# A change to a kernel

A Trainium2 kernel in raw Bass. Each change is traced through the code before it is run; then its result is given, and at the end why.

## The kernel

This version passes the check below. Parts that the changes do not touch are left out, as marked.

~~~python
from contextlib import ExitStack
import concourse.bass as bass
from concourse import mybir
F32 = mybir.dt.float32
F16 = mybir.dt.float16
BF16 = mybir.dt.bfloat16
I32 = mybir.dt.int32
ALU = mybir.AluOpType
ACT = mybir.ActivationFunctionType
AX = mybir.AxisListType
ABSMAX = bass.bass_isa.ReduceOp.absmax
ds = bass.ds
P = 128
# ... lines 14 to 16 left out
QMAX = 127.0
TABLE_UP = 64.0
WEIGHT_UP = 32.0
# ... lines 20 to 22 left out
def language_tower(nc, x, table, lev_emb, prec_emb, scale_w, freq_adj, comb_w, proj, wqkvT, woT, b_out,
                   gamma, beta, w1T, b1, w2T, b2, clip_x, clip_down, w_gate, w_up, w_down,
                   freqs, columns, op_rows, identity, out):
    B, S = x.shape
    V, D = table.shape
    H, HD, F = proj.shape
    I = w_gate.shape[0]
    NT = S // P
    DC = D // P
    NS = freqs.shape[0]
    HALF = D // 2
    PAIRS = H // 2
    PD = 2 * HD
    HV = HD + 1
    HC = w1T.shape[1] // P
    IC = (I + P - 1) // P
    IF = I // P
    IR = I - IF * P
    BT = 2 * S
    NB = B * S // BT
    BK = BT // P
# ... lines 44 to 46 left out
    K1 = 3 * PD + 1
    with ExitStack() as ctx:
# ... lines 49 to 51 left out
        def sem(name):
            if name not in names:
                names[name] = ctx.enter_context(nc.semaphore(name))
            return names[name]
        def after(eng, name, count):
            if not (isinstance(count, int) and count <= 0):
                eng.wait_ge(sem(name), count)
# ... lines 59 to 72 left out
        work = sb("work", [P, NB * PW], F32)
        room = {"work": 0, "h": 0, "x": 0, "hw": 0}
        def carve(where, shape, dt, parts=P):
            base = {"work": work, "h": h_all, "x": x_all, "hw": hid_w}[where]
            n = 1
            for v in shape:
                n *= v
            words = n if dt in (F32, I32) else (n + 1) // 2
            at = room[where]
            room[where] = at + words
            assert room[where] <= base.shape[1], (where, room[where])
            ap = base[0:parts, at:at + words]
            if dt != F32:
                ap = ap.bitcast(dt)
            if len(shape) == 2:
                ap = ap.rearrange("p (a b) -> p a b", a=shape[0])
            if len(shape) == 3:
                ap = ap.rearrange("p (a b c) -> p a b c", a=shape[0], b=shape[1])
            if len(shape) == 4:
                ap = ap.rearrange("p (a b c d) -> p a b c d", a=shape[0], b=shape[1], c=shape[2])
            return ap
        cols = sb("cols", [P, 8], F32)
        ident = sb("ident", [P, P], F32)
        identb = sb("identb", [P, P], BF16)
        small = sb("small", [P, 64], F32)
# ... lines 98 to 100 left out
        wqkv_hl = sb("wqkv_hl", [P, 2, DC, 3 * D], F16)
        wo_hl = sb("wo_hl", [P, 2, DC, D], F16)
        hid_w = sb("hid_w", [P, DC * HC * P + HC * D], F32)
        pstack = sb("pstack", [K1, PAIRS, P], F16)
        bout_r = sb("bout_r", [P, D], F32)
        gamma_r = sb("gamma_r", [P, D], F32)
        beta_r = sb("beta_r", [P, D], F32)
        b2_r = sb("b2_r", [P, D], F32)
        b1_c = sb("b1_c", [P, HC], F32)
        wgT = sb("wgT", [P, DC, IC * P], BF16)
        wuT = sb("wuT", [P, DC, IC * P], BF16)
        wdT = sb("wdT", [P, IC, D], BF16)
        swg = sb("swg", [P, IC], F32)
        swu = sb("swu", [P, IC], F32)
        swd = sb("swd", [P, DC], F32)
        swd_r = sb("swd_r", [P, D], F32)
# ... lines 117 to 122 left out
        psum = [ctx.enter_context(nc.psum_tensor(f"bank{i}", [P, 1024 if i < 4 else 512], F32)) for i in
                (0, 2, 4, 5, 6, 7)]
        bank2 = [psum[0], psum[1]]
        bank1 = psum[2:6]
# ... lines 127 to 132 left out
        w1_hl = carve("hw", [2, DC, HC * P], F16)
        w2_hl = carve("hw", [2, HC, D], F16)
# ... lines 135 to 140 left out
        fr = carve("x", [NS, HALF], F32)
        fadj = carve("x", [HALF], F32)
# ... lines 143 to 168 stand in the diff
        onehot = carve("work", [2, S], F16)
        x1r = [carve("work", [NT, D], F32) for _ in range(2)]
# ... lines 171 to 178 left out
        stack = [carve("work", [2, PAIRS, S], F16, K1) for _ in range(2)]
        v_hl = [[carve("work", [NT, H, HV], F16) for _ in range(2)] for _ in range(2)]
        feat = [carve("work", [4, S], F32) for _ in range(4)]
        kf = [carve("work", [NT, PAIRS * P], F16) for _ in range(2)]
        qf = [carve("work", [PAIRS, S], F16) for _ in range(2)]
        kv_hl = [carve("work", [PAIRS, 2 * HV], F16) for _ in range(2)]
        den = sb("den", [P, 2, H], F32)
        zinv = sb("zinv", [P, 2, H], F32)
# ... lines 187 to 192 stand in the diff
        x2T = [[carve("work", [DC, S], F16) for _ in range(2)] for _ in range(2)]
        hid = [carve("work", [4, S], F32) for _ in range(2)]
# ... lines 195 to 200 stand in the diff
        xqT = [carve("hw", [DC * BT], BF16) for _ in range(2)]
        silu = wqkv_hl[:, :, :, :].rearrange("p h c n -> p (h c n)").bitcast(F32).rearrange("p (i n) -> p i n", n=BT)
        SILUS = silu.shape[1]
        room["x"] = 0
        room["hw"] = 0
# ... lines 206 to 211 stand in the diff
        def rows(ap, n=NT):
            return ap.unsqueeze(1).to_broadcast([P, n, D])
        def gated_banks(i):
            full = [bank2[0][:, 0:512], bank2[0][:, 512:1024], bank2[1][:, 0:512], bank2[1][:, 512:1024],
# ... lines 216 to 219 left out
        def _(sp):
            def load(dst, src, name):
                sp.dma_start(dst, src).then_inc(sem(name), 16)
# ... lines 223 to 233 left out
            sp.wait_ge(sem("tab_zero"), 1)
# ... lines 235 to 238 left out
            sp.wait_ge(sem("lev_ready"), 1)
            sp.dma_start(lev_dram, lev_i[:, :]).then_inc(sem("lev_out"), 16)
            sp.wait_ge(sem("proj_zero"), 1)
            pv = proj.rearrange("(a two) d f -> two d a f", two=2)
# ... lines 243 to 248 stand in the diff
                    after(sp, "onehot", 2 * s - 2)
                    row = ds(s, 1)
                    sp.dma_start(tokb[:, u, 0, :], x[row, :].to_broadcast([P, S])).then_inc(sem(f"tok_in{u}"), 16)
                    sp.dma_start(tokb[0:LV, u, 1, :], x[row, :].to_broadcast([LV, S])).then_inc(sem(f"tok_in{u}"), 16)
                    sp.dma_start(tokb[LV:P, u, 1, :], lev_dram[row, :].to_broadcast([P - LV, S])
# ... lines 254 to 259 stand in the diff
                    after(sp, f"stack_in{w}", landed(s - 2, w, 3))
                    sp.dma_start(qk_dram[w].rearrange("h a (c j) p n -> (j p) (h a c) n", c=DC),
# ... lines 262 to 270 left out
            sp.wait_ge(sem("x2"), B)
            def hidden_dma(t, u):
                if live(t, B):
# ... lines 274 to 279 stand in the diff
                sp.dma_start(out_v[ds(t, 1)].squeeze(0), o_sb[u]).then_inc(sem(f"out_stored{u}"), 16)
            steps(sp, NB, 2, 3, store_dma)
            for u in range(2):
                sp.wait_ge(sem(f"out_stored{u}"), 8 * NB)
        @block.tensor
        def _(pe):
            def split_mm(dst, lhs, rhs, first, last, name=None):
                for n, (a, b) in enumerate(((0, 0), (0, 1), (1, 0))):
                    mm = pe.matmul(dst, lhs[a], rhs[b], start=first and n == 0, stop=last and n == 2)
                return mm
# ... lines 290 to 317 stand in the diff
                    if back < 0:
                        back += len(JOBS)
# ... lines 320 to 329 left out
            def attention_pe(t, u):
                w = (u + 1) % 2
                s = t - 1
                if live(s, B):
                    dst = job_bank(t, u, "x1T")
                    after(pe, "x1", NT * s + NT)
                    for c in range(DC):
                        for k in range(NT):
                            mm = pe.transpose(dst[:, c * S + k * P:c * S + (k + 1) * P],
                                              x1r[w][:, k, c * P:(c + 1) * P], ident[:, :])
                    mm.then_inc(sem("x1T_mm"), 1)
                s = t
                if live(s, B):
                    dst = job_bank(t, u, "embed")
                    after(pe, "onehot", 2 * s + 2)
                    for k in range(NT):
                        for n, (c, hl) in enumerate(((0, 0), (0, 1), (1, 0), (1, 1))):
                            pe.matmul(dst[:, k * D:(k + 1) * D], onehot[:, c, k * P:(k + 1) * P],
                                      tab_hl[:, hl, c, :], start=(n == 0), stop=False)
                        for hl in range(2):
# ... lines 350 to 355 stand in the diff
                    for k in range(NT):
                        after(pe, "qfeat", 2 * s - 1 + k)
                        for g in range(PAIRS):
                            mm = pe.matmul(bank2[k][:, g * P:(g + 1) * P], stack[u][:, 1, g, k * P:(k + 1) * P],
                                           pstack[:, g, :], start=True, stop=True)
                        mm.then_inc(sem("kfeat_mm"), 1)
                s = t - 3
                if live(s, B):
# ... lines 364 to 366 left out
                    for k in range(NT):
                        dst = job_bank(t, u, f"attn{k}")
                        for g in range(PAIRS):
                            mm = split_mm(dst[:, g * 2 * HV:(g + 1) * 2 * HV],
# ... lines 371 to 374 left out
                if live(s, B):
                    after(pe, "x1T_lo", s + 1)
                    for n, name in ((0, "q"), (1, "k")):
                        dst = job_bank(t, u, name)
# ... lines 379 to 434 left out
            def hidden_pe(t, u):
                w = (u + 1) % 2
                s = t - 1
                if live(s, B):
                    after(pe, "x2T_lo", s + 1)
                    for q in range(HC // 2):
                        after(pe, "gelu", HC * s - HC + 2 * q + 2)
                        for m in range(2):
                            i = 2 * q + m
                            dst = bank2[q // 2][:, (i % 4) * S:(i % 4 + 1) * S]
                            for c in range(DC):
                                mm = split_mm(dst, [w1_hl[:, hl, c, i * P:(i + 1) * P] for hl in range(2)],
# ... lines 447 to 449 left out
                if live(s, B):
                    after(pe, f"x2_in{u}", landed(s, u, 1))
                    after(pe, "x2T_lo", s - 1)
                    for c in range(DC):
                        for k in range(NT):
                            mm = pe.transpose(bank1[u][:, c * S + k * P:c * S + (k + 1) * P],
                                              x2r[u][:, k, c * P:(c + 1) * P], ident[:, :])
                    mm.then_inc(sem("x2T_mm"), 1)
                s = t - 2
                if live(s, B):
                    after(pe, "hid_lo", 2 * s + 2)
                    after(pe, "y2", s - 1)
                    for k in range(NT):
                        for c in range(HC):
                            mm = split_mm(bank1[2 + u][:, k * D:(k + 1) * D],
                                          [hid_hl[u][hl][:, c, k * P:(k + 1) * P] for hl in range(2)],
# ... lines 466 to 472 stand in the diff
                for i in range(IC):
                    if i == IC // 2 and live(t, NB):
                        after(pe, "xq", t + 1)
                        after(pe, "xqT", t - 1)
                        dst = bank1[2 + u][:, :].bitcast(BF16)
                        for c in range(DC):
                            for k in range(BK):
                                mm = pe.transpose(dst[:, c * BT + k * P:c * BT + (k + 1) * P],
                                                  xqb[:, k * D + c * P:k * D + (c + 1) * P], identb[:, :])
                        mm.then_inc(sem("xqT_mm"), 1)
                    if live(s, NB):
# ... lines 484 to 487 left out
                        for dst, wT in ((gate, wgT), (up, wuT)):
                            for half in range(2 if i == IF else 1):
                                o = dst[0:P, 0:BT] if i < IF else dst[half * IR:(half + 1) * IR, 0:BT // 2]
                                for c in range(DC):
# ... lines 492 to 494 left out
                                    mm = pe.matmul(o, lhs, rhs, start=(c == 0), stop=(c == DC - 1))
# ... lines 496 to 498 left out
            def down_pe(t, u):
                s = t
                if live(s, NB):
                    after(pe, "pq", s + 1)
                    after(pe, "o_mul", 2 * s - 2)
                    for k in range(BK):
                        half = k // (BK // 2)
                        for i in range(IC):
# ... lines 507 to 512 left out
                            mm = pe.matmul(bank2[u][:, k * D:(k + 1) * D], lhs, rhs, start=(i == 0), stop=(i == IC - 1))
                    mm.then_inc(sem("down2_mm"), 1)
            steps(pe, NB, 2, 3, down_pe)
        @block.scalar
        def _(act):
            A = nc.scalar.activation
# ... lines 519 to 530 stand in the diff
            act.wait_ge(sem("tab64"), 1)
# ... lines 532 to 547 stand in the diff
                    after(act, "kfeat", 2 * s + k + 1)
                    after(act, "kv_mm", s)
                    A(kf[0][:, k, :], feat[k].rearrange("p a n -> p (a n)"), ACT.Copy).then_inc(sem("kf_hi"), 1)
# ... lines 551 to 555 left out
                def query_high(k):
                    after(act, "qfeat", 2 * s + k + 1)
                    after(act, "attn_mm", 2 * s)
                    A(qf[0][:, 4 * k:4 * k + 4, :], feat[2 + k], ACT.Copy).then_inc(sem("qf_hi"), 1)
# ... lines 560 to 623 left out
                if live(s, B):
                    act.wait_ge(sem("setup_done"), 1)
# ... lines 626 to 628 left out
                    for k in range(NT):
                        A(x1r[u][:, k, :], h_all[:, ds(t * (NT * D) + k * D, D)], ACT.Identity,
                          scale=rstd[:, 0, k:k + 1], bias=nmr[:, 0, k:k + 1]).then_inc(sem("x1"), 1)
# ... lines 632 to 635 left out
                if live(s, B):
                    after(act, "kv_mm", s + 1)
                    kvb = bank_of(u, "kv")[:, 0:PAIRS * 2 * HV].rearrange("p (g d) -> p g d", g=PAIRS)
                    for e in range(2):
# ... lines 640 to 645 stand in the diff
                w = (u + 1) % 2
                s = t - 1
                if live(s, B):
                    for c in range(HC):
# ... lines 650 to 653 left out
                        A(hid[k][:, g, :], bank2[k][:, g * S:(g + 1) * S], ACT.Gelu, scale=1.0 / WEIGHT_UP,
                          bias=b1_c[:, c:c + 1]).then_inc(sem("gelu"), 1)
                        if g == 3:
                            after(act, "gelu", HC * s + c + 1)
                            after(act, "down_mm", s - 1)
                            A(hid_hl[w][0][:, 4 * k:4 * k + 4, :], hid[k], ACT.Copy).then_inc(sem("hid_hi"), 1)
                s = t
                if live(s, B):
                    after(act, "x2T_mm", s + 1)
                    after(act, "up_mm", HC // 2 * s - HC // 2)
# ... lines 664 to 669 stand in the diff
                if live(t, NB):
                    after(act, "xq_sub", t)
                    A(x3s, x_all[:, ds(t * (BK * D), BK * D)], ACT.Identity,
                      scale=qs[:, 4:5], bias=cols[:, 6:7]).then_inc(sem("x3s"), 1)
                for i in range(IC):
                    if i == IC // 2 and live(t, NB):
                        after(act, "xqT_mm", t + 1)
                        after(act, "gated_mm", IC * t - IC)
                        A(xqT[u], bank1[2 + u][:, :].bitcast(BF16), ACT.Copy).then_inc(sem("xqT"), 1)
# ... lines 679 to 694 left out
        def _(dve):
            chain = [0]
            def link(ins):
                chain[0] += 1
                ins.then_inc(sem("dve_chain"), 1)
                dve.wait_ge(sem("dve_chain"), chain[0])
            def named(ins, name):
                marks[name] = marks.get(name, 0) + 1
                ins.then_inc(sem(name), 1)
                dve.wait_ge(sem(name), marks[name])
            marks = {}
            TS, TT, STT = dve.tensor_scalar, dve.tensor_tensor, dve.scalar_tensor_tensor
# ... lines 707 to 722 left out
            link(dve.tensor_reduce(small[:, MX:MX + 2], wv, AX.X, ALU.max))
            link(TS(small[:, CLIP:CLIP + 2], small[:, CLIP:CLIP + 2], -1.0, None, ALU.mult))
            named(TT(wv, wv, small[:, MX:MX + 2].unsqueeze(2).to_broadcast([P, 2, 5]), ALU.subtract), "softmax_in")
# ... lines 726 to 753 stand in the diff
            link(TS(raw_tab[:, 1, :], raw_tab[:, 1, :], small[:, KB:KB + 1], None, ALU.mult))
# ... lines 755 to 771 stand in the diff
            link(TS(pos_tab, sc[:, :, 0, :], small[:, COEF:COEF + 1], None, ALU.mult))
            for k in range(1, NS):
                ins = STT(out=pos_tab, in0=sc[:, :, k, :], scalar=small[:, COEF + k:COEF + k + 1],
                          in1=pos_tab, op0=ALU.mult, op1=ALU.add)
                if k < NS - 1:
                    link(ins)
# ... lines 778 to 817 stand in the diff
                    after(dve, "embed_mm", s)
                    for c in range(2):
                        TS(onehot[:, c, :], tokb[:, u, c, :], cols[:, 2 + c:3 + c], None, ALU.is_equal
                           ).then_inc(sem("onehot"), 1)
            def features(k, slot, exp_name, name, s):
                after(dve, exp_name, 2 * s + k + 1)
                f = feat[slot + k].rearrange("p a n -> p (a n)")
                STT(out=f, in0=f, scalar=1.0, in1=bank2[k][:, :], op0=ALU.min, op1=ALU.max).then_inc(sem(name), 1)
            def attention_dve(t, u):
                w = (u + 1) % 2
                s = t - 4
                if live(s, B):
                    after(dve, "y", s + 1)
                    for k in range(NT):
                        ins = dve.bn_stats(stats[:, 1, k, :], y[:, k, :])
                    ins.then_inc(sem("bn2"), 1)
# ... lines 834 to 841 left out
                    dve.wait_ge(sem("setup_done"), 1)
# ... lines 843 to 848 left out
                    dve.wait_ge(sem("setup_done"), 1)
# ... lines 850 to 862 left out
                    dve.wait_ge(sem("setup_done"), 1)
# ... lines 864 to 935 left out
                if live(s, B):
                    after(dve, "qf_hi", 2 * s + 1)
                    after(dve, "attn_mm", 2 * s)
                    TT(qf[1][:, 0:4, :], feat[2], qf[0][:, 0:4, :], ALU.subtract).then_inc(sem("qf_lo0"), 1)
                s = t - 3
                if live(s, B):
# ... lines 942 to 944 left out
                    STT(out=y.rearrange("p k d -> p (k d)"), in0=bank_of(u, "out")[:, :], scalar=1.0 / WEIGHT_UP,
                        in1=xrr[w].rearrange("p k d -> p (k d)"), op0=ALU.mult, op1=ALU.add).then_inc(sem("y"), 1)
                s = t - 2
                if live(s, B):
                    after(dve, "kv_hi", 2 * s + 2)
                    kvb = bank_of(u, "kv")[:, 0:PAIRS * 2 * HV].rearrange("p (g d) -> p g d", g=PAIRS)
                    for e in range(2):
                        r, d = slice(e * F, (e + 1) * F), slice(e * HV, (e + 1) * HV)
# ... lines 953 to 963 stand in the diff
                w = (u + 1) % 2
                s = t - 1
# ... lines 966 to 972 left out
                if live(s, B):
                    after(dve, "x2T_hi", s + 1)
                    after(dve, "up_mm", HC // 2 * s - HC // 2)
                    TT(x2T[u][1], bank1[u][:, :].rearrange("p (c n) -> p c n", c=DC), x2T[u][0], ALU.subtract
                       ).then_inc(sem("x2T_lo"), 1)
# ... lines 978 to 984 left out
                        in1=base, op0=ALU.mult, op1=ALU.add).then_inc(sem("y2"), 1)
# ... lines 986 to 989 left out
                    dve.wait_ge(sem("setup_done"), 1)
# ... lines 991 to 1004 left out
                if live(s, B):
# ... lines 1006 to 1009 left out
                    dve.wait_ge(sem("setup_done"), 1)
                    after(dve, "h1", s + 1)
                    for k in range(NT):
                        ins = dve.bn_stats(stats[:, 1, k, :], h_all[:, ds(s * (NT * D) + k * D, D)])
                    ins.then_inc(sem("bn4"), 1)
                    dve.wait_ge(sem("setup_done"), 1)
                    after(dve, "bn4", s + 1)
                    for k in range(NT):
                        ins = dve.bn_aggr(mv[:, 1, k, :], stats[:, 1, k, :])
                    ins.then_inc(sem("ag4"), 1)
                    after(dve, "ag4", s + 1)
                    TS(veps[:, 1, :], mv[:, 1, :, 1], EPS_LN, None, ALU.add).then_inc(sem("veps4"), 1)
# ... lines 1022 to 1025 left out
                    for k in range(NT):
                        TS(x_all[:, ds(s * (NT * D) + k * D, D)], h_all[:, ds(s * (NT * D) + k * D, D)],
                           rstd[:, 1, k:k + 1], nmr[:, 1, k:k + 1], ALU.mult, ALU.add).then_inc(sem("x3"), 1)
# ... lines 1029 to 1034 stand in the diff
            dve.wait_ge(sem("amax"), B)
            link_reduce = dve.tensor_reduce(qs[:, 0:1], amax[:, :], AX.X, ALU.max)
            named(link_reduce, "amax_all")
# ... lines 1038 to 1046 left out
            def gated_dve(t, u):
                s = t - 1
                for i in range(IC):
                    if i == 1 and live(t, NB):
                        after(dve, "x3s", t + 1)
                        after(dve, "xqT_mm", t)
                        TS(xqb, x3s, -ROUND, QMAX, ALU.add, ALU.min).then_inc(sem("xq_sub"), 1)
                    if i == 2 and live(t, NB):
                        after(dve, "xq_sub", t + 1)
                        TS(xqb, xqb, -QMAX - 1.0, None, ALU.max).then_inc(sem("xq"), 1)
# ... lines 1057 to 1064 left out
                if live(s, NB):
                    largest(s, IC - 1)
            steps(dve, NB + 1, 2, 3, gated_dve)
            dve.wait_ge(sem("pmax"), NB * IC)
# ... lines 1069 to 1074 stand in the diff
                s = t
                if live(s, NB):
                    after(dve, "pr", s + 1)
                    after(dve, "down2_mm", s - 1)
                    TS(pq[u], pr[u], -ROUND, QMAX, ALU.add, ALU.min).then_inc(sem("pq_sub"), 1)
                    after(dve, "pq_sub", s + 1)
                    TS(pq[u], pq[u], -QMAX - 1.0, None, ALU.max).then_inc(sem("pq"), 1)
                s, w = t - 1, (u + 1) % 2
                if live(s, NB):
                    after(dve, "down2_mm", s + 1)
                    after(dve, f"out_stored{w}", landed(s - 2, w, 1))
                    for half in range(2):
                        TT(o_sb[w][:, 2 * half:2 * half + 2, :], bank2[w][:, 512 * half:512 * half + 512].rearrange(
                            "p (k d) -> p k d", k=2), rows(orow[:, :]), ALU.mult).then_inc(sem("o_mul"), 1)
# ... lines 1089 to 1110 stand in the diff
                after(pool, f"veps{n}", s + 1)
                pool.tensor_tensor(rstd[:, (n - 1) % 2, :], veps[:, (n - 1) % 2, :], mhalf[:, :], ALU.pow
                                   ).then_inc(sem(f"rstd{n}"), 1)
            def attention_pool(t, u):
# ... lines 1115 to 1130 left out
                if live(s, B):
                    after(pool, "yn", NT * s + NT)
                    pool.tensor_tensor(y, y, rows(gamma_r[:, :]), ALU.mult).then_inc(sem("x2_mul"), 1)
                s = t - 4
                if live(s, B):
                    after(pool, "x2_mul", s + 1)
                    pool.tensor_tensor(x_all[:, ds(s * (NT * D), NT * D)].rearrange("p (k d) -> p k d", d=D), y,
                                       rows(beta_r[:, :]), ALU.add).then_inc(sem("x2"), 1)
# ... lines 1139 to 1145 left out
                if live(s, B):
                    after(pool, "x1", NT * s + NT)
                    after(pool, "y", s - 1)
# ... lines 1149 to 1154 stand in the diff
                    after(pool, f"x2_in{u}", landed(s, u, 1))
                    after(pool, "y2", s - 1)
                    pool.tensor_tensor(x2b[u], x2r[u], rows(b2_r[:, :]), ALU.add).then_inc(sem("x2b"), 1)
                s = t - 2
                if live(s, B):
# ... lines 1160 to 1162 left out
                    pool.tensor_tensor(h1[u], y2, rows(gamma_r[:, :]), ALU.mult).then_inc(sem("h1_gamma"), 1)
                    after(pool, "h1_gamma", s + 1)
                    pool.tensor_tensor(h1[u], h1[u], rows(beta_r[:, :]), ALU.add).then_inc(sem("h1_beta"), 1)
# ... lines 1166 to 1190 left out
    D, V = L0_tok_symbol_table.shape[1], L0_tok_symbol_table.shape[0]
# ... lines 1192 to 1207 left out
    ins = {
        "x": a(x), "table": a(L0_tok_symbol_table), "lev_emb": a(L0_tok_level_emb), "prec_emb": a(L0_tok_prec_emb),
        "scale_w": a(L0_tok_scale_weights), "freq_adj": a(L0_tok_freq_adjust), "comb_w": a(L0_tok_comb_weights),
        "proj": a(L0_attn_proj), "wqkvT": a(L0_attn_w_qkv, True), "woT": a(L0_attn_w_out, True),
        "b_out": a(L0_attn_b_out), "gamma": a(L0_attn_gamma), "beta": a(L0_attn_beta), "w1T": a(L0_attn_w1, True),
        "b1": a(np.asarray(L0_attn_b1).reshape(-1, P), True), "w2T": a(L0_attn_w2, True), "b2": a(L0_attn_b2), "clip_x": a(L0_ffn_clip_x),
# ... lines 1214 to 1222 left out
~~~

## The check

Each version is built for the chip and then run in the instruction-level simulator with its race detector on. The run must end, and the outputs must be finite and agree with the reference within bounds. A version can fail by a data race, a semaphore race, a deadlock, NaN or inf, wrong values, a read of memory that it has not written, or a refusal by the build. The simulator fills memory that was never written with NaN and refuses most reads of bytes that still belong to an earlier tile.

## Change 1, to the kernel above

~~~diff
--- before.py
+++ after.py
@@ -143,26 +143,17 @@
         arg = carve("x", [NT, NS * HALF], F32)
         turns = carve("x", [NT, NS * HALF], F32)
         pos_tab = carve("x", [NT, D], F32)
-        sc = carve("work", [NT, NS, D], F32)
-        raw_tab = carve("work", [2, D], F32)
         prec_raw = sb("prec_raw", [8, D], F32)
         op_sb = sb("op_sb", [8, P], F32)
-        prec_s = carve("work", [D], F32)
-        w_qkv_raw = carve("work", [DC, 3 * D], F32)
-        w_o_raw = carve("work", [DC, D], F32)
-        p_raw = carve("work", [PAIRS, P], F32, K1 - 1)
-        ones_mat = carve("work", [P], F32)
-        diag = carve("work", [DC, P], F32)
-        w1_raw = carve("h", [DC, HC * P], F32)
-        w2_raw = carve("h", [HC, D], F32)
-        wg_raw = carve("h", [IC, D], F32)
-        wu_raw = carve("h", [IC, D], F32)
-        wd_raw = carve("work", [DC, I], F32)
-        wq_b = carve("work", [IC, D], BF16)
-        wu_b = carve("work", [IC, D], BF16)
-        wd_b = carve("work", [DC, I], BF16)
+        room["x"] = B // 2 * NT * D
+        w1_raw = carve("x", [DC, HC * P], F32)
+        w2_raw = carve("x", [HC, D], F32)
+        room["h"] = 4 * NT * D
+        sc = carve("h", [NT, NS, D], F32)
+        w_qkv_raw = carve("h", [DC, 3 * D], F32)
+        w_o_raw = carve("h", [DC, D], F32)
+        p_raw = carve("h", [PAIRS, P], F32, K1 - 1)
         inv_w = sb("inv_w", [P, 16], F32)
-        room["work"] = 0
         SW, CW, CLIP, MX, SUM, COEF = 0, 5, 10, 12, 14, 20
         KSYM, KLEV, KPRE, SIG, KB = 26, 27, 28, 30, 32
         tokb = sb("tokb", [P, 2, 2, S], I32)
@@ -187,6 +178,8 @@
         an = carve("work", [NT, D], F32)
         aT = [carve("work", [DC, S], F16) for _ in range(2)]
         y = carve("work", [NT, D], F32)
+        raw_tab = carve("work", [2, D], F32)
+        prec_s = carve("work", [D], F32)
         room["work"] = 0
         x2r = [carve("work", [NT, D], F32) for _ in range(2)]
         x2b = [carve("work", [NT, D], F32) for _ in range(3)]
@@ -195,6 +188,14 @@
         hid_hl = [[carve("work", [HC, S], F16) for _ in range(2)] for _ in range(2)]
         y2 = carve("work", [NT, D], F32)
         h1 = [carve("work", [NT, D], F32) for _ in range(2)]
+        wg_raw = carve("work", [IC, D], F32)
+        wu_raw = carve("work", [IC, D], F32)
+        wd_raw = carve("work", [DC, I], F32)
+        wq_b = carve("work", [IC, D], BF16)
+        wu_b = carve("work", [IC, D], BF16)
+        wd_b = carve("work", [DC, I], BF16)
+        ones_mat = carve("work", [P], F32)
+        diag = carve("work", [DC, P], F32)
         room["hw"] = 0
         x3s = carve("hw", [BK * D], F32)
         xqb = carve("hw", [BK * D], BF16)
@@ -206,6 +207,7 @@
         pr = [carve("x", [PW], F32), carve("hw", [PW], F32)]
         pq = [carve("x", [PW], BF16) for _ in range(2)]
         o_sb = [carve("x", [BK, D], F32) for _ in range(2)]
+        CONST_PARTS = 9
         lev_dram = nc.dram_tensor("lev_dram", (B, S), I32).ap()
         qk_dram = nc.dram_tensor("qk_dram", (2, 2, 2, PAIRS, PD, S), F16).ap()
         out_v = out.rearrange("(n c) (t p) d -> n p (c t) d", p=P, c=BT // S)
@@ -243,6 +245,10 @@
             for r in range(3):
                 for e in range(2):
                     load(p_raw[r * PD + e * HD:r * PD + (e + 1) * HD, :, e * F:(e + 1) * F], pv[e], "proj_in")
+            load(w_o_raw, woT.rearrange("(c p) n -> p c n", p=P), "wo_in")
+            for dst, src in ((bout_r, b_out), (gamma_r, gamma), (beta_r, beta), (b2_r, b2)):
+                load(dst[:, :], src.unsqueeze(0).to_broadcast([P, D]), "bias_in")
+            load(b1_c[:, :], b1, "bias_in")
             sp.wait_ge(sem("lev_out"), 16)
             def token_dma(s, u):
                 if live(s, B):
@@ -254,6 +260,10 @@
                                  ).then_inc(sem(f"tok_in{u}"), 16)
             def attention_dma(t, u):
                 token_dma(t + 1, (u + 1) % 2)
+                if isinstance(t, int) and t == 0:
+                    sp.wait_ge(sem("setup_done"), 1)
+                    load(w1_raw, w1T.rearrange("(c p) n -> p c n", p=P), "hidden_in")
+                    load(w2_raw, w2T.rearrange("(c p) n -> p c n", p=P), "hidden_in")
                 s, w = t - 1, (u + 1) % 2
                 if live(s, B):
                     after(sp, "k_lo", s + 1)
@@ -274,6 +284,12 @@
                     after(sp, "x2T_mm", t - 1)
                     after(sp, "x2b", t - 1)
                     sp.dma_start(x2r[u], x_all[:, ds(t * (NT * D), NT * D)]).then_inc(sem(f"x2_in{u}"), 16)
+                if isinstance(t, int) and t == 1:
+                    for dst, src in ((wg_raw, w_gate), (wu_raw, w_up)):
+                        load(dst[:, 0:IF, :], src[0:IF * P, :].rearrange("(c p) n -> p c n", p=P), "gated_in")
+                        for half in range(2):
+                            load(dst[half * IR:(half + 1) * IR, IF, :], src[IF * P:I, :], "gated_in")
+                    load(wd_raw, w_down.rearrange("(c p) n -> p c n", p=P), "gated_in")
             steps(sp, B + 2, 4, 6, hidden_dma)
             def store_dma(t, u):
                 after(sp, "out_ready", t + 1)
@@ -290,28 +306,8 @@
             pe.wait_ge(sem("tab_in"), 80)
             pe.matmul(bank1[0][:, 0:D], op_sb[0:7, :], prec_raw[0:7, :], start=True, stop=True
                       ).then_inc(sem("prec_mm"), 1)
-            pe.wait_ge(sem("identb"), 1)
-            for w, (src, name) in enumerate(((wq_b, "wg_quant"), (wu_b, "wu_quant"))):
-                pe.wait_ge(sem(name), 1)
-                for c in range(DC):
-                    dst = bank2[w][:, 512 * c:512 * c + 384].bitcast(BF16)
-                    for i in range(IC):
-                        mm = pe.transpose(dst[:, i * P:(i + 1) * P], src[:, i, c * P:(c + 1) * P], identb[:, :])
-                mm.then_inc(sem("wguT_mm"), 1)
-            pe.wait_ge(sem("wd_quant"), 1)
-            for i in range(IC + 1):
-                dst = bank1[1 + i // 4][:, 128 * (i % 4):128 * (i % 4) + 128].bitcast(BF16)
-                lo, n = (i * P, P) if i < IF else ((I - IR, IR) if i == IF else (I - P, P))
-                for c in range(DC):
-                    mm = pe.transpose(dst[0:n, c * P:(c + 1) * P], wd_b[:, c, lo:lo + n], identb[:, :])
-            mm.then_inc(sem("wdT_mm"), 1)
-            pe.wait_ge(sem("diag"), 1)
-            pe.wait_ge(sem("ones_ready"), 1)
-            mm = pe.matmul(bank1[3][:, 0:D], ones_mat, diag.rearrange("p c n -> p (c n)"), start=True, stop=True)
-            mm.then_inc(sem("swd_mm"), 1)
-            pe.wait_ge(sem("weights_ready"), 1)
-            pe.wait_ge(sem("act_setup"), 1)
             pe.wait_ge(sem("setup_done"), 1)
+            pe.wait_ge(sem("const_parts"), CONST_PARTS)
             def job_bank(t, u, name):
                 back, step = JOB_NAMES.index(name) - 4, t
                 while True:
@@ -350,6 +346,8 @@
                             mm = pe.matmul(dst[:, k * D:(k + 1) * D], identh[:, :], pos_hl[:, hl, k, :],
                                            start=False, stop=(hl == 1))
                     mm.then_inc(sem("embed_mm"), 1)
+                if isinstance(t, int) and t in (1, 2, 3):
+                    pe.wait_ge(sem("weights_lo"), t)
                 s = t - 2
                 if live(s, B):
                     after(pe, f"stack_in{u}", landed(s, u, 3))
@@ -466,7 +464,31 @@
                                           [w2_hl[:, hl, c, :] for hl in range(2)], c == 0, c == HC - 1)
                     mm.then_inc(sem("down_mm"), 1)
             pe.wait_ge(sem("x2"), B)
+            pe.wait_ge(sem("weights_lo"), 5)
             steps(pe, B + 2, 4, 6, hidden_pe)
+            pe.wait_ge(sem("weights_int"), 1)
+            for w, src in enumerate((wq_b, wu_b)):
+                pe.wait_ge(sem("weights_int"), w + 2)
+                after(pe, "gelu", HC * B)
+                for c in range(DC):
+                    dst = bank2[w][:, 512 * c:512 * c + 384].bitcast(BF16)
+                    for i in range(IC):
+                        mm = pe.transpose(dst[:, i * P:(i + 1) * P], src[:, i, c * P:(c + 1) * P], identb[:, :])
+                mm.then_inc(sem("wguT_mm"), 1)
+            pe.wait_ge(sem("weights_int"), 4)
+            after(pe, "x2T_lo", B)
+            after(pe, "y2", B)
+            for i in range(IC + 1):
+                dst = bank1[1 + i // 4][:, 128 * (i % 4):128 * (i % 4) + 128].bitcast(BF16)
+                lo, n = (i * P, P) if i < IF else ((I - IR, IR) if i == IF else (I - P, P))
+                for c in range(DC):
+                    mm = pe.transpose(dst[0:n, c * P:(c + 1) * P], wd_b[:, c, lo:lo + n], identb[:, :])
+            mm.then_inc(sem("wdT_mm"), 1)
+            pe.wait_ge(sem("weights_int"), 5)
+            pe.wait_ge(sem("ones_ready"), 1)
+            mm = pe.matmul(bank1[3][:, 0:D], ones_mat, diag.rearrange("p c n -> p (c n)"), start=True, stop=True)
+            mm.then_inc(sem("swd_mm"), 1)
+            pe.wait_ge(sem("act_weights"), 1)
             pe.wait_ge(sem("scale_ready"), 1)
             def gated_pe(t, u):
                 s, w = t - 1, (u + 1) % 2
@@ -519,12 +541,13 @@
             act.wait_ge(sem("softmax_in"), 1)
             A(small[:, SW:SW + 12], small[:, SW:SW + 12], ACT.Exp).then_inc(sem("softmax_exp"), 1)
             act.wait_ge(sem("wqkv_in"), 16)
-            A(wqkv_hl[:, 0], w_qkv_raw, ACT.Copy, scale=WEIGHT_UP).then_inc(sem("wqkv_hi"), 1)
+            A(wqkv_hl[:, 0], w_qkv_raw, ACT.Copy, scale=WEIGHT_UP).then_inc(sem("weights_hi"), 1)
             act.wait_ge(sem("wo_in"), 16)
-            A(wo_hl[:, 0], w_o_raw, ACT.Copy, scale=WEIGHT_UP).then_inc(sem("wo_hi"), 1)
+            A(wo_hl[:, 0], w_o_raw, ACT.Copy, scale=WEIGHT_UP).then_inc(sem("weights_hi"), 1)
             act.wait_ge(sem("sin_arg"), 1)
             scv = sc.rearrange("p t s (h e) -> p t (s h) e", e=2)
             A(scv[:, :, :, 0], arg, ACT.Sin).then_inc(sem("sines"), 1)
+            A(turns, arg, ACT.Abs).then_inc(sem("cos_arg"), 1)
             act.wait_ge(sem("cos_arg"), 1)
             act.wait_ge(sem("sines"), 1)
             A(scv[:, :, :, 1], turns, ACT.Sin, scale=-1.0, bias=cols[:, 4:5]).then_inc(sem("sines"), 1)
@@ -532,16 +555,7 @@
             A(tab_hl[:, 0], raw_tab, ACT.Copy).then_inc(sem("tab_hi"), 1)
             act.wait_ge(sem("pos_sum"), 1)
             A(pos_hl[:, 0], pos_tab, ACT.Copy).then_inc(sem("pos_hi"), 1)
-            act.wait_ge(sem("w1_in"), 16)
-            A(w1_hl[:, 0], w1_raw, ACT.Copy, scale=WEIGHT_UP).then_inc(sem("w1_hi"), 1)
-            act.wait_ge(sem("w2_in"), 16)
-            A(w2_hl[:, 0], w2_raw, ACT.Copy, scale=WEIGHT_UP).then_inc(sem("w2_hi"), 1)
-            for w, dst in enumerate((wgT, wuT)):
-                act.wait_ge(sem("wguT_mm"), w + 1)
-                for c in range(DC):
-                    ins = A(dst[:, c, :], bank2[w][:, 512 * c:512 * c + 384].bitcast(BF16), ACT.Copy)
-            ins.then_inc(sem("act_setup"), 1)
-            act.wait_ge(sem("setup_done"), 1)
+            act.wait_ge(sem("const_parts"), CONST_PARTS)
             def attention_act(t, u):
                 w = (u + 1) % 2
                 def key_high(k):
@@ -640,6 +654,10 @@
                         A(kv_hl[0][e * F:(e + 1) * F, :, e * HV:(e + 1) * HV],
                           kvb[e * F:(e + 1) * F, :, e * HV:(e + 1) * HV],
                           ACT.Copy, scale=KV_DOWN).then_inc(sem("kv_hi"), 1)
+                if isinstance(t, int) and t == 1:
+                    act.wait_ge(sem("hidden_in"), 32)
+                    for hl, raw in ((w1_hl, w1_raw), (w2_hl, w2_raw)):
+                        A(hl[:, 0], raw, ACT.Copy, scale=WEIGHT_UP).then_inc(sem("weights_hi"), 1)
             steps(act, B + 4, 5, 5, attention_act)
             act.wait_ge(sem("x2"), B)
             def hidden_act(t, u):
@@ -664,6 +682,18 @@
                     A(x2T[u][0], bank1[u][:, :].rearrange("p (c n) -> p c n", c=DC), ACT.Copy
                       ).then_inc(sem("x2T_hi"), 1)
             steps(act, B + 2, 4, 6, hidden_act)
+            for w, dst in enumerate((wgT, wuT)):
+                act.wait_ge(sem("wguT_mm"), w + 1)
+                for c in range(DC):
+                    A(dst[:, c, :], bank2[w][:, 512 * c:512 * c + 384].bitcast(BF16), ACT.Copy)
+            act.wait_ge(sem("wdT_mm"), 1)
+            A(wdT[:, 0:3, :].rearrange("p i d -> p (i d)"), bank1[1][:, 0:384].bitcast(BF16), ACT.Copy)
+            A(wdT[:, 3, :], bank1[1][:, 384:512].bitcast(BF16), ACT.Copy)
+            A(wdT[:, 4, :], bank1[2][:, 0:128].bitcast(BF16), ACT.Copy)
+            A(wdT[0:IR, 5, :], bank1[2][0:IR, 128:256].bitcast(BF16), ACT.Copy)
+            A(wdT[IR:P, 5, :], bank1[2][IR:P, 256:384].bitcast(BF16), ACT.Copy)
+            act.wait_ge(sem("swd_mm"), 1)
+            A(swd_r[:, :], bank1[3][:, 0:D], ACT.Copy).then_inc(sem("act_weights"), 1)
             act.wait_ge(sem("scale_ready"), 1)
             def gated_act(t, u):
                 s = t - 1
@@ -726,28 +756,28 @@
             link(TT(fr[:, NS - 1, :], fr[:, NS - 1, :], fadj, ALU.mult))
             frv = fr.rearrange("p s h -> p (s h)")
             for k in range(NT):
-                link(TS(arg[:, k, :], frv, cols[:, k:k + 1], None, ALU.mult))
+                ins = TS(arg[:, k, :], frv, cols[:, k:k + 1], None, ALU.mult)
+            link(ins)
             link(TS(turns, arg, 1.0 / (2.0 * PI), ROUND, ALU.mult, ALU.add))
             link(TS(turns, turns, -ROUND, None, ALU.add))
             for part in TWO_PI:
                 link(STT(out=arg, in0=turns, scalar=-part, in1=arg, op0=ALU.mult, op1=ALU.add))
             named(TS(arg, arg, PI, -PI, ALU.min, ALU.max), "sin_arg")
-            named(STT(out=turns, in0=arg, scalar=-1.0, in1=arg, op0=ALU.mult, op1=ALU.max), "cos_arg")
             dve.wait_ge(sem("softmax_exp"), 1)
             link(dve.tensor_reduce(small[:, SUM:SUM + 2], wv, AX.X, ALU.add))
             link(dve.reciprocal(small[:, SUM:SUM + 2], small[:, SUM:SUM + 2]))
             link(TT(wv, wv, small[:, SUM:SUM + 2].unsqueeze(2).to_broadcast([P, 2, 5]), ALU.mult))
-            link(TS(small[:, COEF:COEF + 5], small[:, SW:SW + 5], small[:, CW + 3:CW + 4], 0.1 * TABLE_UP, ALU.mult, ALU.mult))
-            link(TS(small[:, COEF + 5:COEF + 6], small[:, CW:CW + 1], TABLE_UP, None, ALU.mult))
-            link(TS(small[:, KSYM:KSYM + 1], small[:, CW + 4:CW + 5], TABLE_UP, None, ALU.mult))
-            link(TS(small[:, KLEV:KLEV + 1], small[:, CW + 2:CW + 3], 0.15 * TABLE_UP, None, ALU.mult))
-            link(TS(small[:, KPRE:KPRE + 1], small[:, CW + 1:CW + 2], 0.2 * TABLE_UP, None, ALU.mult))
-            link(TS(small[:, KB:KB + 1], cols[:, 7:8], small[:, KLEV:KLEV + 1], None, ALU.mult))
-            link(TS(small[:, KB + 1:KB + 2], cols[:, 7:8], -1.0, 1.0, ALU.mult, ALU.add))
+            TS(small[:, COEF:COEF + 5], small[:, SW:SW + 5], small[:, CW + 3:CW + 4], 0.1 * TABLE_UP, ALU.mult, ALU.mult)
+            TS(small[:, COEF + 5:COEF + 6], small[:, CW:CW + 1], TABLE_UP, None, ALU.mult)
+            TS(small[:, KSYM:KSYM + 1], small[:, CW + 4:CW + 5], TABLE_UP, None, ALU.mult)
+            TS(small[:, KLEV:KLEV + 1], small[:, CW + 2:CW + 3], 0.15 * TABLE_UP, None, ALU.mult)
+            TS(small[:, KPRE:KPRE + 1], small[:, CW + 1:CW + 2], 0.2 * TABLE_UP, None, ALU.mult)
+            TS(small[:, KB + 1:KB + 2], cols[:, 7:8], -1.0, 1.0, ALU.mult, ALU.add)
+            link(TS(small[:, SIG:SIG + 2], small[:, CLIP:CLIP + 2], 1.0, QMAX, ALU.add, ALU.mult))
+            TS(small[:, KB:KB + 1], cols[:, 7:8], small[:, KLEV:KLEV + 1], None, ALU.mult)
+            link(dve.reciprocal(small[:, SIG:SIG + 2], small[:, SIG:SIG + 2]))
             link(STT(out=small[:, KB:KB + 1], in0=small[:, KB + 1:KB + 2], scalar=small[:, KSYM:KSYM + 1],
                      in1=small[:, KB:KB + 1], op0=ALU.mult, op1=ALU.add))
-            link(TS(small[:, SIG:SIG + 2], small[:, CLIP:CLIP + 2], 1.0, QMAX, ALU.add, ALU.mult))
-            link(dve.reciprocal(small[:, SIG:SIG + 2], small[:, SIG:SIG + 2]))
             dve.wait_ge(sem("tab_in"), 80)
             dve.wait_ge(sem("prec_mm"), 1)
             link(TS(prec_s, bank1[0][:, 0:D], small[:, KPRE:KPRE + 1], None, ALU.mult))
@@ -755,17 +785,8 @@
             named(STT(out=raw_tab[:, 0, :], in0=raw_tab[:, 0, :], scalar=small[:, KSYM:KSYM + 1], in1=prec_s,
                       op0=ALU.mult, op1=ALU.add), "tab64")
             dve.wait_ge(sem("ident_in"), 16)
-            named(dve.tensor_copy(identb[:, :], ident[:, :]), "identb")
             link(dve.tensor_copy(identh[:, :], ident[:, :]))
             link(dve.memset(mhalf[:, :], -0.5))
-            dve.wait_ge(sem("wqkv_hi"), 1)
-            link(STT(out=wqkv_hl[:, 1], in0=w_qkv_raw, scalar=WEIGHT_UP, in1=wqkv_hl[:, 0], op0=ALU.mult, op1=ALU.subtract))
-            dve.wait_ge(sem("wo_hi"), 1)
-            link(STT(out=wo_hl[:, 1], in0=w_o_raw, scalar=WEIGHT_UP, in1=wo_hl[:, 0], op0=ALU.mult, op1=ALU.subtract))
-            dve.wait_ge(sem("proj_in"), 96)
-            link(dve.memset(pstack[3 * PD:K1, :, :], 1.0))
-            link(dve.tensor_copy(pstack[0:3 * PD, :, :], p_raw))
-            link(TT(pstack[2 * PD:3 * PD, :, :], p_raw[2 * PD:3 * PD], pstack[2 * PD:3 * PD, :, :], ALU.subtract))
             dve.wait_ge(sem("tab_hi"), 1)
             link(TT(tab_hl[:, 1], raw_tab, tab_hl[:, 0], ALU.subtract))
             dve.wait_ge(sem("sines"), 2)
@@ -778,40 +799,24 @@
             named(ins, "pos_sum")
             dve.wait_ge(sem("pos_hi"), 1)
             link(TT(pos_hl[:, 1], pos_tab, pos_hl[:, 0], ALU.subtract))
-            for w, (raw, q, s, name) in enumerate(((wg_raw, wq_b, swg, "wg"), (wu_raw, wu_b, swu, "wu"),
-                                                   (wd_raw, wd_b, swd, "wd"))):
+            named(TS(small[:, 60:61], cols[:, 0:1], 1.0, None, ALU.mult), "setup_done")
+            def split_weight(n, hl, raw):
+                dve.wait_ge(sem("weights_hi"), n)
+                named(STT(out=hl[:, 1], in0=raw, scalar=WEIGHT_UP, in1=hl[:, 0], op0=ALU.mult, op1=ALU.subtract), "weights_lo")
+            def feature_weights():
+                dve.wait_ge(sem("proj_in"), 96)
+                link(dve.tensor_copy(pstack[0:3 * PD, :, :], p_raw))
+                named(TT(pstack[2 * PD:3 * PD, :, :], p_raw[2 * PD:3 * PD], pstack[2 * PD:3 * PD, :, :], ALU.subtract),
+                      "weights_lo")
+            def integer_weights(raw, q, s):
                 n = raw.shape[1]
-                dve.wait_ge(sem(name + "_in"), 16 * (3 if w < 2 else 1))
+                dve.wait_ge(sem("gated_in"), 7 * 16)
                 link(dve.tensor_reduce(s[:, :], raw, AX.X, ALU.max, apply_absolute_value=True))
                 link(TS(s[:, :], s[:, :], 1.0 / QMAX, None, ALU.mult))
                 link(dve.reciprocal(inv_w[:, 0:n], s[:, :]))
                 link(TT(raw, raw, inv_w[:, 0:n].unsqueeze(2).to_broadcast([P, n, raw.shape[2]]), ALU.mult))
                 link(TS(raw, raw, ROUND, -ROUND, ALU.add, ALU.add))
-                named(TS(q, raw, QMAX, None, ALU.min), name + "_quant")
-            for c in range(DC):
-                ins = TS(diag[:, c, :], ident[:, :], swd[:, c:c + 1], None, ALU.mult)
-                if c < DC - 1:
-                    link(ins)
-            named(ins, "diag")
-            dve.wait_ge(sem("w1_hi"), 1)
-            link(STT(out=w1_hl[:, 1], in0=w1_raw, scalar=WEIGHT_UP, in1=w1_hl[:, 0], op0=ALU.mult, op1=ALU.subtract))
-            dve.wait_ge(sem("w2_hi"), 1)
-            link(STT(out=w2_hl[:, 1], in0=w2_raw, scalar=WEIGHT_UP, in1=w2_hl[:, 0], op0=ALU.mult, op1=ALU.subtract))
-            dve.wait_ge(sem("wdT_mm"), 1)
-            link(dve.tensor_copy(wdT[:, 0:3, :].rearrange("p i d -> p (i d)"), bank1[1][:, 0:384].bitcast(BF16)))
-            link(dve.tensor_copy(wdT[:, 3, :], bank1[1][:, 384:512].bitcast(BF16)))
-            link(dve.tensor_copy(wdT[:, 4, :], bank1[2][:, 0:128].bitcast(BF16)))
-            link(dve.tensor_copy(wdT[0:IR, 5, :], bank1[2][0:IR, 128:256].bitcast(BF16)))
-            link(dve.tensor_copy(wdT[IR:P, 5, :], bank1[2][IR:P, 256:384].bitcast(BF16)))
-            dve.wait_ge(sem("swd_mm"), 1)
-            named(dve.tensor_copy(swd_r[:, :], bank1[3][:, 0:D]), "weights_ready")
-            dve.wait_ge(sem("act_setup"), 1)
-            for i in range(2):
-                link(dve.memset(stack[i][3 * PD:K1], 1.0))
-                link(dve.memset(v_hl[i][0][:, :, :, HD:HV], 1.0))
-                link(dve.memset(v_hl[i][1][:, :, :, HD:HV], 0.0))
-                link(dve.memset(kv_hl[i], 0.0))
-            named(TS(small[:, 60:61], cols[:, 0:1], 1.0, None, ALU.mult), "setup_done")
+                named(TS(q, raw, QMAX, None, ALU.min), "weights_int")
             def compare(s, u):
                 if live(s, B):
                     after(dve, f"tok_in{u}", landed(s, u, 3))
@@ -953,11 +958,19 @@
                         ins = STT(out=kv_hl[1][r, :, d], in0=kvb[r, :, d], scalar=KV_DOWN, in1=kv_hl[0][r, :, d],
                                   op0=ALU.mult, op1=ALU.subtract)
                     ins.then_inc(sem("kv_lo"), 1)
+                if isinstance(t, int) and t == 0:
+                    feature_weights()
+                if isinstance(t, int) and t == 1:
+                    split_weight(2, wo_hl, w_o_raw)
+                    split_weight(3, w1_hl, w1_raw)
+                    split_weight(4, w2_hl, w2_raw)
             def split_low(s, u, n, name):
                 STT(out=qk_hl[:, 1, n], in0=bank_of(u, name)[:, :].rearrange("p (c n) -> p c n", c=DC),
                     scalar=1.0 / WEIGHT_UP, in1=qk_hl[:, 0, n], op0=ALU.mult, op1=ALU.subtract
                     ).then_inc(sem(name + "_lo"), 1)
             compare(0, 0)
+            dve.wait_ge(sem("const_parts"), CONST_PARTS)
+            split_weight(1, wqkv_hl, w_qkv_raw)
             steps(dve, B + 4, 5, 5, attention_dve)
             dve.wait_ge(sem("x2"), B)
             def hidden_dve(t, u):
@@ -1029,6 +1042,16 @@
                     after(dve, "x3", NT * s + NT)
                     dve.tensor_reduce(amax[:, ds(s, 1)], x_all[:, ds(s * (NT * D), NT * D)], AX.X, ALU.max,
                                       apply_absolute_value=True).then_inc(sem("amax"), 1)
+                if isinstance(t, int) and t == 1:
+                    named(dve.tensor_copy(identb[:, :], ident[:, :]), "weights_int")
+                    integer_weights(wg_raw, wq_b, swg)
+                if isinstance(t, int) and t == 2:
+                    integer_weights(wu_raw, wu_b, swu)
+                if isinstance(t, int) and t == 3:
+                    integer_weights(wd_raw, wd_b, swd)
+                    for c in range(DC):
+                        ins = TS(diag[:, c, :], ident[:, :], swd[:, c:c + 1], None, ALU.mult)
+                    named(ins, "weights_int")
             def b2_slot(t, u):
                 return x2b[u].rearrange("p k d -> p (k d)")
             steps(dve, B + 3, 4, 6, hidden_dve)
@@ -1069,6 +1092,7 @@
             named(dve.tensor_reduce(qs[:, 6:7], pmax[:, :], AX.X, ALU.max), "pmax_all")
             dve.wait_ge(sem("gpmax"), 1)
             link(TT(qs[:, 8:9], qs[:, 7:8], small[:, SIG + 1:SIG + 2], ALU.mult))
+            dve.wait_ge(sem("act_weights"), 1)
             link(TS(orow[:, :], swd_r[:, :], qs[:, 8:9], None, ALU.mult))
             named(dve.reciprocal(qs[:, 5:6], qs[:, 8:9]), "down_scale")
             def down_dve(t, u):
@@ -1089,22 +1113,15 @@
             steps(dve, NB + 1, 3, 2, down_dve)
         @block.gpsimd
         def _(pool):
-            def load(dst, src, name):
-                pool.dma_start(dst, src).then_inc(sem(name), 16)
             pool.memset(raw_tab, 0.0).then_inc(sem("tab_zero"), 1)
             pool.memset(p_raw, 0.0).then_inc(sem("proj_zero"), 1)
-            load(w_o_raw, woT.rearrange("(c p) n -> p c n", p=P), "wo_in")
-            for name, dst, src in (("wg_in", wg_raw, w_gate), ("wu_in", wu_raw, w_up)):
-                load(dst[:, 0:IF, :], src[0:IF * P, :].rearrange("(c p) n -> p c n", p=P), name)
-                for half in range(2):
-                    load(dst[half * IR:(half + 1) * IR, IF, :], src[IF * P:I, :], name)
-            load(wd_raw, w_down.rearrange("(c p) n -> p c n", p=P), "wd_in")
-            load(w1_raw, w1T.rearrange("(c p) n -> p c n", p=P), "w1_in")
-            load(w2_raw, w2T.rearrange("(c p) n -> p c n", p=P), "w2_in")
-            for dst, src in ((bout_r, b_out), (gamma_r, gamma), (beta_r, beta), (b2_r, b2)):
-                load(dst[:, :], src.unsqueeze(0).to_broadcast([P, D]), "bias_in")
-            load(b1_c[:, :], b1, "bias_in")
-            pool.memset(ones_mat, 1.0).then_inc(sem("ones_ready"), 1)
+            done = 0
+            for dst, value in [(v_hl[i][hl][:, :, :, HD:HV], 1.0 - hl) for i in range(2) for hl in range(2)] + [
+                    (kv_hl[0], 0.0), (kv_hl[1], 0.0), (pstack[3 * PD:K1, :, :], 1.0)] + [
+                    (stack[i][3 * PD:K1], 1.0) for i in range(2)]:
+                after(pool, "const_parts", done)
+                pool.memset(dst, value).then_inc(sem("const_parts"), 1)
+                done += 1
             pool.wait_ge(sem("bias_in"), 80)
             pool.wait_ge(sem("setup_done"), 1)
             def power(n, s):
@@ -1149,6 +1166,7 @@
                     pool.tensor_tensor(xrr[w], x1r[w], rows(bout_r[:, :]), ALU.add).then_inc(sem("xr"), 1)
             steps(pool, B + 4, 5, 5, attention_pool)
             pool.wait_ge(sem("x2"), B)
+            pool.memset(ones_mat, 1.0).then_inc(sem("ones_ready"), 1)
             def hidden_pool(t, u):
                 s = t
                 if live(s, B):
~~~

### Trace

1. Hunks in order.
- Carves: `w1_raw`, `w2_raw` go into x from `B // 2 * NT * D`. `sc`, `w_qkv_raw`, `w_o_raw`, `p_raw` go into h from `4 * NT * D`. `raw_tab`, `prec_s` follow `y`. The gated raws, bf16 copies, `ones_mat` and `diag` follow `h1`.
- SP: takes the pool's loads; `hidden_in` at attention t=0, `gated_in` at hidden t=1.
- PE: gated transposes and the `swd_r` matmul move after `hidden_pe`; waits on `weights_lo`, `weights_int`, `const_parts`.
- ACT: `Abs` for the cosine, w1/w2 high halves at t=1, evacuation of the transposes after hidden.
- DVE: links dropped; split and integer work moved into steps.
- Pool: nine constant memsets, late `ones_mat`.

2. Shapes. `c * S` over DC halves of a 512-word bank gives DC=2, S=256, D=256, NT=2. `4 * k:4 * k + 4` over two k gives PAIRS=8, so H=16, HD=16, K1=97. Five weights give NS=5, HALF=128. `q // 2` and `HC // 2` with two hid halves give HC=8. IC=6, IF=5, IR=64 fit I=704. B is not printed; the old h carves (7168 words, 512 per batch) need B of at least 14. B=16 fits the shapes and the input's name.

3. Does the x carve fit and stay alone? At B=16 it starts at 4096: w1_raw 2048, w2_raw 2048, ending at 8192 = 16*512, exactly x_all. The printed x carves below it (640+128+1280+1280+512=3840) end under 4096. The load waits `setup_done`. x_all batch 8 begins at 4096 and is written by pool at t=12, whereas the raws are last read by `split_weight(4, ...)` at DVE t=1. Pool at t=12 depends on `y` marks DVE raised later in its FIFO. Ordered.

4. Does h clash with live batches? 2048: sc 2560 to 4608 (batches 4 to 8); w_qkv 1536 to 6144 (9 to 11); w_o 512 to 6656 (12); p_raw 1024 to 7680 (13, 14). Under 8192. Batch 4 is reached at t=4; sc is last read before `setup_done`. w_qkv is read by `split_weight(1, ...)` before the loop, p_raw at t=0, w_o at t=1. Each is long before its batch.

5. Work. `raw_tab` and `prec_s` sit past all attention tiles, so pool's early memset meets no constant. Hidden tiles: x2r 1024, x2b 1536, x2T 1024, hid 2048, hid_hl 4096, y2 512, h1 1024 = 11264; the new tiles bring 18368. For these tiles `NB * PW` with NB=8 needs PW of 2296; PW is not printed, and IF*BT+BT/2 = 2816 would give 22528. The `gated_in` loads into this region come after SP's `x2 >= B`, when every attention batch has been consumed.

6. Dropped links on DVE. `TS(small[:, KLEV...])` is unlinked and read by the KB `TS`; between them `link(TS(small[:, SIG...` is waited. The Vector queue is strict FIFO, as the Trainium skill's PSUM page says of these engines, so the linked instruction completes after the earlier ones. KB is written before the linked reciprocal, and the KB `STT` comes after that wait. The SIG reciprocal follows its own linked producer. The arg loop links its last trip before `turns` reads all of arg. No unprotected read here.

7. Cosine. DVE's last use of `turns` is as in0 of the linked STTs before `sin_arg`; ACT waits `sin_arg`, writes `turns` by Abs, waits `cos_arg`, then reads. Pi/2 minus |arg| is unchanged. Abs is an ordinary ACT function with fp32 SBUF operands.

8. Constants. v_hl 2*2=4, kv_hl 2, pstack 1, stack 2: total 9 = `CONST_PARTS`. The memsets are chained by `after(pool, "const_parts", done)`. PE, ACT and DVE all wait for 9 before touching these tiles. SP writes stack rows 0 to 95; the memset is row 96, disjoint. DVE writes pstack rows 0 to 95 likewise. Pool touches no PSUM.

9. `weights_lo` counts: split 1 gives 1, feature_weights 2, wo 3, w1 4, w2 5. PE at t=1 waits 1 before q/k of s=0; at t=2 waits 2 ahead of the `pstack` matmuls; at t=3 waits 3 ahead of s=t-3. Hidden waits 5. `weights_hi` is raised by ACT alone in order 1 to 4, and the DVE thresholds match.

10. Can DVE stall in a cycle? At the end of its t=1 it waits `weights_hi` 3, from ACT's end of t=1, which needs `hidden_in` 32, issued by SP at t=0 after `setup_done`. PE t=1 needs only count 1, PE t=2 count 2 from DVE's end of t=0. ACT's t=1 chain needs nothing printed from DVE t=2. DVE setup no longer waits proj, and SP's loads for setup precede its `setup_done` wait. Both loads target the full 32, so no partial count is used. No cycle. The trips tested with `isinstance(t, int)` must be unrolled; `steps` is left out, but the arguments 5 and 4 match the largest trip used, 3 in hidden.

11. `gated_in`: 3 + 3 + 1 = 7 loads, waited as 112 in full. Both 64-row halves of chunk IF are written, so no NaN remains. `weights_int`: identb 1, wg 2, wu 3, wd 4, diag 5; PE asks 1, 2, 3, 4, 5. diag's trips use distinct columns and the named one is last.

12. PSUM after hidden. bank2: PE waits `gelu` 128 = HC*B, ACT's last reads. bank1[1] was x2T's: `x2T_lo` B follows `x2T_hi`. bank1[2] and [3] were down outputs: `y2` B. ACT reads bank2[w] while PE writes other banks; wdT reads from bank1[1], [2] follow `wdT_mm`, and swd goes to bank1[3]. The Trainium skill says different banks may be accessed together. `act_weights` is on ACT's last copy, after which PE starts gated; `wgT`, `wuT`, `wdT` are ready and the banks free.

13. `swd_r`: DVE reads it after `act_weights`. `ones_mat` is written after pool's `x2 >= B` and PE waits `ones_ready`. Gated products overwriting diag or wd_b come after `gated_mm`, which PE issues after the swd matmul. Biases: five SP loads, 80, still waited by pool, on whose results later readers depend.

14. Removed names (`act_setup`, `weights_ready`, `wg_quant`, `identb` as a semaphore): every printed wait on them is removed too; the unprinted lines cannot be inspected.

15. Weighing: no fault found. The riskiest new access is w1_raw in x_all's upper half; it is closed by `split_weight(3, w1_hl, w1_raw)` at t=1, eleven steps before batch 8. Residual doubt lies in unseen `steps`, PW and B. The forecast is a pass.

Verdict before the run: it passes the check (chance of passing: 84 in 100).

### Result

The version passed the check.

## Why change 1 passed

A near version failed with a data race:

~~~text
RaceCondition: Serialization hazard (Pool instruction with Q7 core 6 writing SBUF partitions 96-111 then Pool instruction with Q7 core 0 writing SBUF partitions 96-111): the earlier instruction is Pool instruction #9 and engine Pool is only synchronized with Pool instructions through #4 when the current instruction issues; two Q7 cores both reading, or both writing, the same 16 SBUF partitions at the same time can corrupt data and hang the Pool engine (seen on trn2 hardware). Make the Pool engine wait for the earlier instruction's completion before it issues the current one.
Earlier instruction:
[cut]
~~~

From that version to this one:

~~~diff
--- before.py
+++ after.py
@@ -208,4 +208,5 @@
         pq = [carve("x", [PW], BF16) for _ in range(2)]
         o_sb = [carve("x", [BK, D], F32) for _ in range(2)]
+        CONST_PARTS = 9
         lev_dram = nc.dram_tensor("lev_dram", (B, S), I32).ap()
         qk_dram = nc.dram_tensor("qk_dram", (2, 2, 2, PAIRS, PD, S), F16).ap()
@@ -307,5 +308,5 @@
                       ).then_inc(sem("prec_mm"), 1)
             pe.wait_ge(sem("setup_done"), 1)
-            pe.wait_ge(sem("const_parts"), 1)
+            pe.wait_ge(sem("const_parts"), CONST_PARTS)
             def job_bank(t, u, name):
                 back, step = JOB_NAMES.index(name) - 4, t
@@ -555,5 +556,5 @@
             act.wait_ge(sem("pos_sum"), 1)
             A(pos_hl[:, 0], pos_tab, ACT.Copy).then_inc(sem("pos_hi"), 1)
-            act.wait_ge(sem("const_parts"), 1)
+            act.wait_ge(sem("const_parts"), CONST_PARTS)
             def attention_act(t, u):
                 w = (u + 1) % 2
@@ -969,5 +970,5 @@
                     ).then_inc(sem(name + "_lo"), 1)
             compare(0, 0)
-            dve.wait_ge(sem("const_parts"), 1)
+            dve.wait_ge(sem("const_parts"), CONST_PARTS)
             split_weight(1, wqkv_hl, w_qkv_raw)
             steps(dve, B + 4, 5, 5, attention_dve)
@@ -1115,10 +1116,11 @@
             pool.memset(raw_tab, 0.0).then_inc(sem("tab_zero"), 1)
             pool.memset(p_raw, 0.0).then_inc(sem("proj_zero"), 1)
-            for i in range(2):
-                pool.memset(v_hl[i][0][:, :, :, HD:HV], 1.0)
-                pool.memset(v_hl[i][1][:, :, :, HD:HV], 0.0)
-                pool.memset(kv_hl[i], 0.0)
-                pool.memset(stack[i][3 * PD:K1], 1.0)
-            pool.memset(pstack[3 * PD:K1, :, :], 1.0).then_inc(sem("const_parts"), 1)
+            done = 0
+            for dst, value in [(v_hl[i][hl][:, :, :, HD:HV], 1.0 - hl) for i in range(2) for hl in range(2)] + [
+                    (kv_hl[0], 0.0), (kv_hl[1], 0.0), (pstack[3 * PD:K1, :, :], 1.0)] + [
+                    (stack[i][3 * PD:K1], 1.0) for i in range(2)]:
+                after(pool, "const_parts", done)
+                pool.memset(dst, value).then_inc(sem("const_parts"), 1)
+                done += 1
             pool.wait_ge(sem("bias_in"), 80)
             pool.wait_ge(sem("setup_done"), 1)
~~~

The place most likely to break is the Pool's run of memsets. The settled rule is that a Pool compute instruction counts its Q7 cores from its operand's start partition. A `kv_hl` memset starts at partition 0, so core 6 writes 96-111. A `stack[i][3 * PD:K1]` or `pstack[3 * PD:K1, :, :]` memset starts at row 96, so core 0 writes there. The Trainium skill's GPSIMD page says consecutive Pool instructions are not a barrier between cores.

The near version issued its memsets with no wait between them and raised `const_parts` only on the last. Its message gives this hazard: core 6, then core 0, on 96-111, with the Pool synchronized only through #4. The pair is not named; likely it is `kv_hl[0]` and then `stack[0]`.

In this version `after(pool, "const_parts", done)` makes each memset wait for the one before. The first has no wait, but it and the two memsets ahead of it all start at partition 0. Row-96 memsets come last, so the map switches once in the run. The consumers' waits rise to `CONST_PARTS` because all nine memsets now increment. DVE's wait also likely orders the last row-96 memset before the Pool's later start-0 work, through `veps`; part of `attention_pool` is left out.

On a chip. No chip run of this version is shown, and a pass in the simulator leaves that open.

The trace in hindsight. The forecast was right. Step 8 decided it: nine increments, and "The memsets are chained". It did not say why the chain matters, that the core map shifts with the start partition, so it covers the main risk only in part.

Step 2's "Five weights give NS=5" is most likely false: the code writes six coefficients, `COEF:COEF + 5` and `COEF + 5:COEF + 6`, so NS=6. Then Step 3's "3840" becomes 4480, past 4096; these x carves overlap `w1_raw`, safely, because the load waits `setup_done`. Step 4's "p_raw 1024 to 7680" becomes 8192, exactly 16*512, and its batch ranges shift.

Steps 5, 10 and 13 rested partly on unseen lines (PW, `steps`, gated code). The pass settles that the carves fit and these orders hold in the simulator.

To carry over. When constant memsets move to the Pool engine, compare each operand's start partition with those of the earlier memsets, not just its neighbours'; where it changes over shared partitions, check that the Pool waits for the earlier memset's completion.
